# Dummy matmuls in the TensorE stalls between and inside the attention and MoE phases

A Trainium2 kernel in raw Bass, reviewed for correctness before it was run.

## The reference

~~~python
import numpy as np
import jax
import jax.numpy as jnp
def _softmax(x, axis=-1):
    return jax.nn.softmax(x, axis=axis)
def _gelu(x):
    return jax.nn.gelu(x, approximate=True)
def _silu(x):
    return jax.nn.silu(x)
def _sigmoid(x):
    return jax.nn.sigmoid(x)
def _layernorm(x, axis=-1, eps=1e-05):
    m = jnp.mean(x, axis=axis, keepdims=True)
    v = jnp.var(x, axis=axis, keepdims=True)
    return (x - m) / jnp.sqrt(v + eps)
def _scatter_add(tgt, idx, src, axis=0):
    return tgt.at[idx].add(src)
def _segment_sum(src, seg, n):
    return jax.ops.segment_sum(src, seg, n)
kernel_name = 'mk_sandwich_d2_jaxref_r8_40702d'
def setup_inputs(seed: int=0):
    np.random.seed(seed)
    _w = jnp.asarray
    def _L0_attn_setup():
        import jax, jax.numpy as jnp
        import numpy as np
        B, S, QD = (2, 512, 256)
        H, D = (32, 64)
        INNER = H * D
        key = jax.random.key(seed)
        ks = jax.random.split(key, 6)
        scale = 1.0 / np.sqrt(QD)
        return {'hidden_states': jax.random.normal(ks[0], (B, S, QD), dtype=jnp.float32), 'Wq': jax.random.normal(ks[1], (QD, INNER), dtype=jnp.float32) * scale, 'Wk': jax.random.normal(ks[2], (QD, INNER), dtype=jnp.float32) * scale, 'Wv': jax.random.normal(ks[3], (QD, INNER), dtype=jnp.float32) * scale, 'Wo': jax.random.normal(ks[4], (INNER, QD), dtype=jnp.float32) * (1.0 / np.sqrt(INNER)), 'bo': jax.random.normal(ks[5], (QD,), dtype=jnp.float32) * 0.01}
    _L0_attn_in = _L0_attn_setup()
    def _L0_ffn_setup():
        import jax, jax.numpy as jnp
        import numpy as np
        SEQ, BS, D, F, E = (128, 2, 256, 256, 8)
        key = jax.random.key(seed)
        ks = jax.random.split(key, 8)
        s = 0.02
        return {'hidden_states': jax.random.normal(ks[0], (SEQ, BS, D), jnp.float32), 'router_w': jax.random.normal(ks[1], (D, E), jnp.float32) * s, 'gate_w': jax.random.normal(ks[2], (E, D, F), jnp.float32) * s, 'up_w': jax.random.normal(ks[3], (E, D, F), jnp.float32) * s, 'down_w': jax.random.normal(ks[4], (E, F, D), jnp.float32) * s, 'shared_gate_w': jax.random.normal(ks[5], (D, F), jnp.float32) * s, 'shared_up_w': jax.random.normal(ks[6], (D, F), jnp.float32) * s, 'shared_down_w': jax.random.normal(ks[7], (F, D), jnp.float32) * s}
    _L0_ffn_in = _L0_ffn_setup()
    def _L1_attn_setup():
        import jax, jax.numpy as jnp
        import numpy as np
        D_MODEL = 256
        N_Q = 32
        N_KV = 8
        HEAD_DIM = D_MODEL // N_Q
        N_REP = N_Q // N_KV
        QKV_OUT = HEAD_DIM * (N_Q + 2 * N_KV)
        key = jax.random.key(seed)
        ks = jax.random.split(key, 6)
        s = 1.0 / np.sqrt(D_MODEL)
        x = jax.random.normal(ks[0], (2, 256, D_MODEL), dtype=jnp.float32)
        Wqkv = jax.random.normal(ks[1], (D_MODEL, QKV_OUT), dtype=jnp.float32) * s
        bqkv = jax.random.normal(ks[2], (QKV_OUT,), dtype=jnp.float32) * 0.02
        Wo = jax.random.normal(ks[3], (D_MODEL, D_MODEL), dtype=jnp.float32) * s
        bo = jax.random.normal(ks[4], (D_MODEL,), dtype=jnp.float32) * 0.02
        return {'x': x, 'Wqkv': Wqkv, 'bqkv': bqkv, 'Wo': Wo, 'bo': bo}
    _L1_attn_in = _L1_attn_setup()
    def _L1_ffn_setup():
        import jax, jax.numpy as jnp
        import numpy as np
        SEQ, BS, D, F, E = (128, 2, 256, 256, 8)
        key = jax.random.key(seed)
        ks = jax.random.split(key, 8)
        s = 0.02
        return {'hidden_states': jax.random.normal(ks[0], (SEQ, BS, D), jnp.float32), 'router_w': jax.random.normal(ks[1], (D, E), jnp.float32) * s, 'gate_w': jax.random.normal(ks[2], (E, D, F), jnp.float32) * s, 'up_w': jax.random.normal(ks[3], (E, D, F), jnp.float32) * s, 'down_w': jax.random.normal(ks[4], (E, F, D), jnp.float32) * s, 'shared_gate_w': jax.random.normal(ks[5], (D, F), jnp.float32) * s, 'shared_up_w': jax.random.normal(ks[6], (D, F), jnp.float32) * s, 'shared_down_w': jax.random.normal(ks[7], (F, D), jnp.float32) * s}
    _L1_ffn_in = _L1_ffn_setup()
    _d = {'L0_attn_hidden_states': _L0_attn_in['hidden_states'], 'L0_attn_Wq': _L0_attn_in['Wq'], 'L0_attn_Wk': _L0_attn_in['Wk'], 'L0_attn_Wv': _L0_attn_in['Wv'], 'L0_attn_Wo': _L0_attn_in['Wo'], 'L0_attn_bo': _L0_attn_in['bo'], 'L0_ffn_router_w': _L0_ffn_in['router_w'], 'L0_ffn_gate_w': _L0_ffn_in['gate_w'], 'L0_ffn_up_w': _L0_ffn_in['up_w'], 'L0_ffn_down_w': _L0_ffn_in['down_w'], 'L0_ffn_shared_gate_w': _L0_ffn_in['shared_gate_w'], 'L0_ffn_shared_up_w': _L0_ffn_in['shared_up_w'], 'L0_ffn_shared_down_w': _L0_ffn_in['shared_down_w'], 'L1_attn_Wqkv': _L1_attn_in['Wqkv'], 'L1_attn_bqkv': _L1_attn_in['bqkv'], 'L1_attn_Wo': _L1_attn_in['Wo'], 'L1_attn_bo': _L1_attn_in['bo'], 'L1_ffn_router_w': _L1_ffn_in['router_w'], 'L1_ffn_gate_w': _L1_ffn_in['gate_w'], 'L1_ffn_up_w': _L1_ffn_in['up_w'], 'L1_ffn_down_w': _L1_ffn_in['down_w'], 'L1_ffn_shared_gate_w': _L1_ffn_in['shared_gate_w'], 'L1_ffn_shared_up_w': _L1_ffn_in['shared_up_w'], 'L1_ffn_shared_down_w': _L1_ffn_in['shared_down_w']}
    _x0 = _d['L0_attn_hidden_states']
    _d['L0_attn_hidden_states'] = jax.random.normal(jax.random.fold_in(jax.random.key(seed), 1), (2, 512, 256), dtype=_x0.dtype)
    del _x0
    return _d
def reference(L0_attn_hidden_states, L0_attn_Wq, L0_attn_Wk, L0_attn_Wv, L0_attn_Wo, L0_attn_bo, L0_ffn_router_w, L0_ffn_gate_w, L0_ffn_up_w, L0_ffn_down_w, L0_ffn_shared_gate_w, L0_ffn_shared_up_w, L0_ffn_shared_down_w, L1_attn_Wqkv, L1_attn_bqkv, L1_attn_Wo, L1_attn_bo, L1_ffn_router_w, L1_ffn_gate_w, L1_ffn_up_w, L1_ffn_down_w, L1_ffn_shared_gate_w, L1_ffn_shared_up_w, L1_ffn_shared_down_w):
    def _L0_attn_ref(hidden_states, Wq, Wk, Wv, Wo, bo):
        import jax, jax.numpy as jnp
        import numpy as np
        B, S, QD = (2, 512, 256)
        H, D = (32, 64)
        INNER = H * D
        b, s, _ = hidden_states.shape
        def proj(W):
            return (hidden_states @ W).reshape(b, s, H, D).transpose(0, 2, 1, 3)
        q = jax.nn.relu(proj(Wq))
        k = jax.nn.relu(proj(Wk))
        v = proj(Wv)
        kv = jnp.einsum('bhsd,bhse->bhde', k, v)
        qkv = jnp.einsum('bhsd,bhde->bhse', q, kv)
        key_sum = k.sum(axis=2)
        normalizer = jnp.einsum('bhsd,bhd->bhs', q, key_sum)
        normalizer = jnp.clip(normalizer, 1e-06, None)[..., None]
        out = qkv / normalizer
        out = out.transpose(0, 2, 1, 3).reshape(b, s, INNER)
        return out @ Wo + bo
    def _L0_ffn_ref(hidden_states, router_w, gate_w, up_w, down_w, shared_gate_w, shared_up_w, shared_down_w):
        import jax, jax.numpy as jnp
        import numpy as np
        SEQ, BS, D, F, E = (128, 2, 256, 256, 8)
        S, B, Dm = hidden_states.shape
        x = hidden_states.reshape(-1, Dm)
        logits = x @ router_w
        expert_idx = jnp.argmax(logits, axis=-1)
        score = jax.nn.sigmoid(jnp.max(logits, axis=-1))
        xs = x * score[:, None]
        n_experts = router_w.shape[1]
        out = jnp.zeros_like(x)
        for e in range(n_experts):
            m = (expert_idx == e)[:, None]
            xe = jnp.where(m, xs, 0.0)
            h = jax.nn.silu(xe @ gate_w[e]) * (xe @ up_w[e])
            out = out + jnp.where(m, h @ down_w[e], 0.0)
        shared = jax.nn.silu(x @ shared_gate_w) * (x @ shared_up_w) @ shared_down_w
        return (out + shared).reshape(S, B, Dm)
    def _L1_attn_ref(x, Wqkv, bqkv, Wo, bo):
        import jax, jax.numpy as jnp
        import numpy as np
        D_MODEL = 256
        N_Q = 32
        N_KV = 8
        HEAD_DIM = D_MODEL // N_Q
        N_REP = N_Q // N_KV
        QKV_OUT = HEAD_DIM * (N_Q + 2 * N_KV)
        bsz, seqlen, _ = x.shape
        qkv = jnp.einsum('bsd,df->bsf', x, Wqkv) + bqkv
        q_end = HEAD_DIM * N_Q
        k_end = q_end + HEAD_DIM * N_KV
        q = qkv[..., :q_end].reshape(bsz, seqlen, N_Q, HEAD_DIM)
        k = qkv[..., q_end:k_end].reshape(bsz, seqlen, N_KV, HEAD_DIM)
        v = qkv[..., k_end:].reshape(bsz, seqlen, N_KV, HEAD_DIM)
        k = jnp.repeat(k, N_REP, axis=2)
        v = jnp.repeat(v, N_REP, axis=2)
        scores = jnp.einsum('bqhd,bkhd->bhqk', q, k) / np.sqrt(HEAD_DIM).astype(np.float32)
        attn = jax.nn.softmax(scores, axis=-1)
        out = jnp.einsum('bhqk,bkhd->bqhd', attn, v).reshape(bsz, seqlen, D_MODEL)
        return jnp.einsum('bsd,de->bse', out, Wo) + bo
    def _L1_ffn_ref(hidden_states, router_w, gate_w, up_w, down_w, shared_gate_w, shared_up_w, shared_down_w):
        import jax, jax.numpy as jnp
        import numpy as np
        SEQ, BS, D, F, E = (128, 2, 256, 256, 8)
        S, B, Dm = hidden_states.shape
        x = hidden_states.reshape(-1, Dm)
        logits = x @ router_w
        expert_idx = jnp.argmax(logits, axis=-1)
        score = jax.nn.sigmoid(jnp.max(logits, axis=-1))
        xs = x * score[:, None]
        n_experts = router_w.shape[1]
        out = jnp.zeros_like(x)
        for e in range(n_experts):
            m = (expert_idx == e)[:, None]
            xe = jnp.where(m, xs, 0.0)
            h = jax.nn.silu(xe @ gate_w[e]) * (xe @ up_w[e])
            out = out + jnp.where(m, h @ down_w[e], 0.0)
        shared = jax.nn.silu(x @ shared_gate_w) * (x @ shared_up_w) @ shared_down_w
        return (out + shared).reshape(S, B, Dm)
    x = L0_attn_hidden_states
    x = x + _layernorm(_L0_attn_ref(_layernorm(x, axis=-1), L0_attn_Wq, L0_attn_Wk, L0_attn_Wv, L0_attn_Wo, L0_attn_bo), axis=-1)
    x = x + _layernorm(_L0_ffn_ref(_layernorm(x, axis=-1), L0_ffn_router_w, L0_ffn_gate_w, L0_ffn_up_w, L0_ffn_down_w, L0_ffn_shared_gate_w, L0_ffn_shared_up_w, L0_ffn_shared_down_w), axis=-1)
    x = x + _layernorm(_L1_attn_ref(_layernorm(x, axis=-1), L1_attn_Wqkv, L1_attn_bqkv, L1_attn_Wo, L1_attn_bo), axis=-1)
    x = x + _layernorm(_L1_ffn_ref(_layernorm(x, axis=-1), L1_ffn_router_w, L1_ffn_gate_w, L1_ffn_up_w, L1_ffn_down_w, L1_ffn_shared_gate_w, L1_ffn_shared_up_w, L1_ffn_shared_down_w), axis=-1)
    return x
_drawn_inputs = setup_inputs
def setup_inputs(seed=0):
    import zlib
    import numpy as np
    out = dict(_drawn_inputs(seed))
    spreads = {}
    factors = {}
    for name, (base, spread) in spreads.items():
        noise = np.random.default_rng([zlib.crc32(name.encode()), seed]).standard_normal(out[name].shape)
        drawn = base * np.exp(spread * noise) if base else spread * noise
        out[name] = jnp.asarray(drawn.astype(out[name].dtype))
    for name, factor in factors.items():
        out[name] = (out[name] * factor).astype(out[name].dtype)
    return out
~~~

## The kernel before

This version passed the check below.

Parts that the change does not touch are left out, as marked.

~~~python
from contextlib import ExitStack
import concourse.bass as bass
from concourse import mybir
F32 = mybir.dt.float32
F32R = mybir.dt.float32r
BF16 = mybir.dt.bfloat16
I32 = mybir.dt.int32
U32 = mybir.dt.uint32
ALU = mybir.AluOpType
ACT = mybir.ActivationFunctionType
AX = mybir.AxisListType
P = 128
B, S, D = 2, 512, 256
NT = B * S // P
TB = S // P
KC = D // P
EPS = 1e-5
BLOCKS = 4
INNER = 2048
SL = 512
NS = INNER // SL
CH = SL // P
HC = 64
NORMS = SL // HC
E, F = 8, 256
FC = F // P
NR = NT + E - 1
NSF = 6
NXG = 8
NU = NT + NR
# ... lines 31 to 34 left out
NQ, NKV, HD = 32, 8, 8
GH = NQ // NKV
QKV = HD * (NQ + 2 * NKV)
KEND = HD * (NQ + NKV)
HW = 32
NKT = B * NKV // GH
Q_AT, K_AT, LO_AT = (0, 1), (0, 2), (2, 1)
MAXAT, MAXN = 3 * HD, 3
VW = 32
NG = B * NKV
SCALE = float(1.0 / HD ** 0.5)
def build(nc, a, out):
    ctx = ExitStack()
    with ctx:
        def sem(name):
            return ctx.enter_context(nc.semaphore(name))
# ... lines 51 to 60 left out
        LIMIT = nc.sbuf_usable_end
        ctx.enter_context(nc.sbuf_tensor("arena", [P, (LIMIT - base - 256) // 4], F32))
# ... lines 63 to 173 left out
        psum = ctx.enter_context(nc.psum_tensor("psum", [P, 8 * 512], F32))
        ps = [psum[:, i * 512:(i + 1) * 512] for i in range(8)]
        sorted_x = [nc.dram_tensor(f"sorted_x{l}", [NR * P, D + 2], F32).ap() for l in range(2)]
        routed_y = [nc.dram_tensor(f"routed_y{l}", [NR + B * S, D], F32).ap() for l in range(2)]
# ... lines 178 to 209 left out
        best_ready, score_ready, score_put = per_layer("best_ready"), per_layer("score_ready"), per_layer("score_put")
        scattered = per_layer("scattered")
        xg_loaded = [[sem(f"xg_loaded{l}_{i}") for i in range(NXG)] for l in range(2)]
        xgT_made, xgT_ready = per_layer("xgT_made"), per_layer("xgT_ready")
# ... lines 214 to 217 left out
        gathered = [[sem(f"gathered{l}_{t}") for t in range(0, NT, 2)] for l in range(2)]
        qkv_made, qkv_ready, turn_copied = (sem(n) for n in ("qkv_made", "qkv_ready", "turn_copied"))
        k_hi_made, q_hi_made, k_stacked, q_stacked = (per_layer(n) for n in ("k_hi_made", "q_hi_made", "k_stacked", "q_stacked"))
        l1_consts, l1_ordered = sem("l1_consts"), sem("l1_ordered")
        vals_ready = sem("vals_ready")
# ... lines 223 to 229 left out
        TURN_X = ((4, 5, 6, 7), (0, 1, 0, 1), (0, 1, 5, 6), (0, 1, 0, 1))
        block = ctx.enter_context(nc.Block())
        def split_mm(o, lhs, rhs, start, stop, **kw):
            nc.tensor.matmul(o, lhs[0], rhs[0], start=start, stop=False, **kw)
            nc.tensor.matmul(o, lhs[0], rhs[1], start=False, stop=False, **kw)
            return nc.tensor.matmul(o, lhs[1], rhs[0], start=False, stop=stop, **kw)
        HEAD = [("Q", 0, j) for j in range(2, CH)] + [("G", 0, c) for c in range(KC)]
        HEAD += [("S", 0, 0), ("Q", 1, 0), ("KV", 0, 0), ("Q", 1, 1), ("N", 0, 0), ("Q", 1, 2), ("Q", 1, 3)]
        HEAD += [("S", 1, 0), ("G", 1, 0), ("N", 1, 0), ("G", 1, 1), ("BC", 0, 0), ("KV", 1, 0)]
        TAIL = [("KVO", 0, 0), ("K+", 0, 0), ("BC", 0, 1), ("KVO", 0, 1), ("K+", 0, 1), ("BC", 0, 2),
# ... lines 240 to 243 left out
        STREAM = [(0, ("K", b, t)) for b in range(B) for t in range(TB)] + [(0, ("Q", 0, j)) for j in range(2)]
# ... lines 245 to 248 left out
        PRODUCTS = [x_ for x_ in STREAM if x_[1][0] != "OUT"]
        BY_ACT = [x_ for x_ in PRODUCTS if x_[1][0] in ("K", "G", "Q", "KVO")]
        BY_DVE = [x_ for x_ in PRODUCTS if x_[1][0] in ("K", "S", "KV", "N", "KVO", "BC")]
        BANKS = 4
# ... lines 253 to 293 left out
        def small_loads(sp):
# ... lines 295 to 299 left out
            for l in range(2):
                for i in range(NR):
                    load(sp, sorted_x[l][i * P:(i + 1) * P, 0:D], zeros[:], zeroed)
                sp.dma_start(sorted_x[l].rearrange("(r p) d -> p r d", p=P)[:, :, D:D + 2],
                             pad_no[:].bitcast(F32), allow_slow_non_contiguous=True).then_inc(zeroed, 16)
        SMALL = 16 * 4
        def shared_loads(sp, l):
# ... lines 307 to 314 left out
        def sp_moe(sp, l):
            pre = f"L{l}_ffn_"
            shared_loads(sp, l)
            sp.wait_ge(y_ready, (2 * l + 1) * NT)
            for e in range(E):
                for i, n in enumerate(("gate", "up")):
                    load(sp, w_gu[:, e, :, i * F:(i + 1) * F], a[f"{pre}{n}_w"][e].rearrange("(c p) f -> p c f", p=P),
                         moe_w[l])
                load(sp, w_d[:, e], a[f"{pre}down_w"][e].rearrange("(c p) f -> p c f", p=P), moe_w[l])
            sp.wait_ge(scattered[l], 16 * NT)
            def fetch(r):
                if r >= NXG:
# ... lines 327 to 339 left out
        N_CONSTS = 13
        def gpsimd_program(pool):
# ... lines 342 to 355 left out
            g.memset(mhalf[:], -0.5).then_inc(consts, 1)
            link(g.memset(ident[:], 0.0))
            g.affine_select(out=ident[:], in_=ident[:], compare_op=ALU.not_equal, fill=1.0, base=0,
                            pattern=[[-1, P]], channel_multiplier=1).then_inc(consts, 1)
            tables(pool, link)
# ... lines 361 to 373 left out
        def tables(pool, link):
# ... lines 375 to 379 left out
            g.affine_select(out=up_to[:], in_=up_to[:], compare_op=ALU.is_ge, fill=0.0, base=0,
                            pattern=[[1, E], [-1, E]], channel_multiplier=0).then_inc(consts, 1)
            kw = dict(channel_multiplier=0, allow_small_or_imprecise_dtypes=True)
            g.iota(rows_at[:], pattern=[[P, NT]], base=0, **kw).then_inc(consts, 1)
            g.iota(tile_no[:], pattern=[[1, 16]], base=0, **kw).then_inc(consts, 1)
# ... lines 385 to 392 left out
        def pool_rstd(pool, of, p, half):
            sl = slice(half * TB, (half + 1) * TB)
            n = 2 * p + half
            pool.wait_ge(consts, 3)
            pool.wait_ge(var_ready[of], 2 * (n + 1))
            nc.gpsimd.tensor_tensor(rstd[of][:, sl], var[of][:, sl], mhalf[:, sl], ALU.pow).then_inc(rstd_ready[of], 1)
            pool.wait_ge(rstd_ready[of], 2 * n + 1)
# ... lines 400 to 457 left out
        def pool_moe(pool, l):
# ... lines 459 to 470 left out
            for t in range(NT):
                g.indirect_dma_start(sorted_x[l][:, :], bass.IndirectOffsetOnAxis(ap=slot[:, t:t + 1], axis=0),
                                     xn_id[:, t, :], None).then_inc(scattered[l], 16)
            if l == 0:
                pool_l1(pool)
# ... lines 476 to 481 left out
        CASTS = 10
        def vector_program(dve):
# ... lines 484 to 494 left out
            dve.wait_ge(consts, 4)
            by_row = ident[:].rearrange("p (t q r) -> p r t q", t=TB, r=NORMS)
            v.tensor_reduce(pick_q[:], by_row[:, :, :, 0:2], AX.X, ALU.add).then_inc(const_casts, 1)
            v.tensor_reduce(lo_rows4[:], ident[:].rearrange("p (t r) -> p t r", t=TB)[:, :, NORMS:2 * NORMS], AX.X,
                            ALU.add).then_inc(const_casts, 1)
            dve.wait_ge(const_casts, 2)
# ... lines 501 to 509 left out
            def close_stats(of, half):
# ... lines 511 to 514 left out
                settle()
                v.tensor_scalar(var[of][:, sl], mv[:, sl, 1], EPS, None, ALU.add).then_inc(var_ready[of], 1)
                v.tensor_scalar(nmean[of][:, sl], mv[:, sl, 0], -1.0, None, ALU.mult).then_inc(var_ready[of], 1)
            def y_tiles(p, tiles, make_y):
                for t in tiles:
                    make_y(t)
                for t in tiles:
                    dve.wait_ge(y_ready, p * NT + t + 1)
                    tile_stats(y, t)
            sums_from = [0, 0]
# ... lines 525 to 569 left out
            def l0_y(t):
                dve.wait_ge(out_done, t // 2 + 1)
                v.tensor_tensor(y[:, t, :], acc[t // TB][t % TB // 2][:, t % 2 * D:(t % 2 + 1) * D], bo0[:],
                                ALU.add).then_inc(y_ready, 1)
            def first_batch(i):
                if i == 1:
# ... lines 576 to 671 left out
        def dve_moe(dve, link, l, normalise_x):
# ... lines 673 to 741 left out
            def moe_y(t):
                if t % 2 == 0:
                    dve.wait_ge(gathered[l][t // 2], 16)
                v.tensor_tensor(y[:, t, :], y[:, t, :], y_shared[:, t, :], ALU.add).then_inc(y_ready, 1)
            return moe_y
        def scalar_program(act):
            def turn(p, i):
                act.wait_ge(xT_made, 4 * p + i + 1)
                cols = slice(i * 256, (i + 1) * 256)
# ... lines 751 to 773 left out
            weight_hi("k", 0)
            turn(0, 0)
            turn(0, 1)
            normalise(0, 1)
            turn(0, 2)
            turn(0, 3)
            weight_hi("q", 0)
            for s, n in PRODUCTS:
# ... lines 782 to 805 left out
            normalise(1, 0)
            turn(1, 0)
            turn(1, 1)
            act_moe(act, 0, turn)
            nc.scalar.activation(warm[:], ones[:, 0:1], ACT.Exp)
            normalise(2, 0)
            turn(2, 0)
            turn(2, 1)
            act_l1(act, normalise, turn, complete)
            turn(3, 0)
            turn(3, 1)
            act_moe(act, 1, turn)
            complete(BLOCKS - 1)
        def act_moe(act, l, turn):
            def silu(u):
                act.wait_ge(gu_made[l], u + 1)
# ... lines 822 to 826 left out
            def copy_h(u):
                act.wait_ge(hT_made[l], u + 1)
                if u >= 2:
                    act.wait_ge(d_made[l], u - 1)
                nc.scalar.activation(hT[u % 2][:], ps[4 + u % 2][:, 0:F].rearrange("p (c n) -> p c n", c=FC),
                                     ACT.Copy).then_inc(hT_ready[l], 1)
            def copy_rows(r):
                act.wait_ge(xgT_made[l], r + 1)
                if r >= 2:
                    act.wait_ge(gu_made[l], NSF + r - 1)
                nc.scalar.activation(xgT[r % 2][:], ps[r % 2][:, 0:D].rearrange("p (c n) -> p c n", c=KC),
                                     ACT.Copy).then_inc(xgT_ready[l], 1)
            silu(0)
            silu(1)
            copy_h(0)
            turn(2 * l + 1, 2)
            turn(2 * l + 1, 3)
            copy_h(1)
            act.wait_ge(best_ready[l], 1)
            nc.scalar.activation(half_score[:], best[:], ACT.Tanh, scale=0.5).then_inc(score_ready[l], 1)
            silu(2)
            for i in range(3, NU + 1):
                if i < NU:
                    silu(i)
                copy_h(i - 1)
                for r in rows_at_unit(i):
                    copy_rows(r)
        def rows_at_unit(i):
            return [0, 1] if i == NSF - 1 else [i + 2 - NSF] if NSF <= i and i + 2 - NSF < NR else []
        def tensor_program(pe):
            mm = nc.tensor.matmul
            def turn_x(p, parts):
                if p == 0:
                    pe.wait_ge(consts, 4)
                for i in parts:
                    bank_no = TURN_X[p][i]
                    if bank_no in TURN_X[p][:i]:
                        pe.wait_ge(xT_ready, 4 * p + TURN_X[p].index(bank_no) + 1)
                    for t in (2 * i, 2 * i + 1):
                        pe.wait_ge(xn_ready[t // TB], TB * p + t % TB + 1)
                        for c in range(KC):
                            last = nc.tensor.transpose(ps[bank_no][:, c * 256 + t % 2 * P:c * 256 + (t % 2 + 1) * P],
                                                       xn[:, t, c * P:(c + 1) * P], ident[:])
                    last.then_inc(xT_made, 1)
            pe_l0(pe, turn_x)
            pe_moe(pe, 0, turn_x)
            pe_l1(pe, turn_x)
            pe_moe(pe, 1, turn_x)
        def pe_l0(pe, turn_x):
            mm = nc.tensor.matmul
            turn_x(0, range(2))
            def out_mm(s, b, t, j):
                o = acc[b][t // 2][:, t % 2 * D:(t % 2 + 1) * D]
                tok = slice(t * P, (t + 1) * P)
                return split_mm(o, (q_hi[b][:, j, tok], q_lo[b][:, j, tok]), (kvo_hi[b][:, j], kvo_lo[b][:, j]),
                                start=(s == 0 and j == 0 and t % 2 == 0), stop=(s == NS - 1 and j == CH - 1),
                                skip_group_check=True)
            for s, n in STREAM:
                kind, b, i = n
                if kind == "OUT":
                    if i % 2 == 0:
                        pe.wait_ge(dve_done, dve_through(s, ("KVO", b, i // 2)))
                    pe.wait_ge(q_lo_ready, (s * B + b) * CH + i + 1)
                    for t in range(TB):
                        last = out_mm(s, b, t, i)
                        if s == NS - 1 and i == CH - 1 and t % 2:
                            last.then_inc(out_done, 1)
                    continue
                pos = PRODUCTS.index((s, n))
                if pos >= BANKS:
                    before = PRODUCTS[pos - BANKS]
                    if before in BY_DVE:
                        pe.wait_ge(dve_done, dve_through(*before))
                    else:
                        pe.wait_ge(act_done, act_through(*before))
                pt = bank(s, n)
                if kind == "K":
                    if (s, b, i) == (0, 0, 1):
                        turn_x(0, range(2, 4))
                    if (b, i) == (0, 0):
                        pe.wait_ge(w_lo_ready["k"], s + 1)
                    if s == 0:
                        pe.wait_ge(xT_lo_ready, (b * TB + i) // 2 + 1)
                    tok = slice((b * TB + i) * P, (b * TB + i + 1) * P)
                    for c in range(KC):
                        last = split_mm(pt[:], (xT_hi[:, c, tok], xT_lo[:, c, tok]), (wk_hi[:, c], wk_lo[:, c]),
                                        c == 0, c == KC - 1)
                elif kind == "Q":
                    if (b, i) == (0, 0):
                        pe.wait_ge(w_lo_ready["q"], s + 1)
                    ch, tok = slice(i * P, (i + 1) * P), slice(b * S, (b + 1) * S)
                    for c in range(KC):
                        last = split_mm(pt[:], (wq_hi[:, c, ch], wq_lo[:, c, ch]), (xT_hi[:, c, tok], xT_lo[:, c, tok]),
                                        c == 0, c == KC - 1)
# ... lines 921 to 928 left out
                elif kind == "S":
                    pe.wait_ge(ksum_ready, s * B + b + 1)
                    for j in range(CH):
                        last = mm(pt[:, j * P:(j + 1) * P], ksum[b][:, j * P:(j + 1) * P], ones[:], start=True, stop=True)
                elif kind == "KV":
                    pe.wait_ge(w_loaded["v"], 16 * (s + 1))
                    pe.wait_ge(act_done, act_through(s, ("G", b, KC - 1)))
                    for j in range(CH):
                        for c in range(KC):
                            for h in range(2):
                                ch = slice(j * P + h * HC, j * P + (h + 1) * HC)
                                last = mm(pt[h * HC:(h + 1) * HC, j * HC:(j + 1) * HC], wv_f[:, c, ch], kx[:, c, ch],
                                          start=(c == 0), stop=(c == KC - 1), skip_group_check=True)
                elif kind == "N":
                    pe.wait_ge(dve_done, dve_through(s, ("S", b, 0)))
                    pe.wait_ge(act_done, act_through(s, ("Q", b, CH - 1)))
                    for j in range(CH):
                        for t in range(TB):
                            last = mm(pt[t * 32:(t + 1) * 32, 0:P], nk[b][:, j * 32:(j + 1) * 32],
                                      q[b][:, j, t * P:(t + 1) * P], start=(j == 0), stop=(j == CH - 1),
                                      skip_group_check=True)
                elif kind == "KVO":
                    pe.wait_ge(w_loaded["o"], 16 * (s + 1))
                    pe.wait_ge(dve_done, dve_through(s, ("KV", b, 0)))
                    for j in (2 * i, 2 * i + 1):
                        last = mm(pt[:, j % 2 * D:(j % 2 + 1) * D], kv[b][:, j], wo_f[:, j], start=True, stop=True)
                else:
                    pe.wait_ge(rec_ready, (s * B + b + 1) * TB)
                    if (s, b, i) == (0, 0, 0):
                        pe.wait_ge(const_casts, CASTS)
                    last = mm(pt[:], pick_r[:, i], rec2[b][:], start=True, stop=True)
                last.then_inc(product, 1)
        def pe_moe(pe, l, turn_x):
            mm = nc.tensor.matmul
            p = 2 * l + 1
            if l == 0:
                pe.wait_ge(small_loaded, SMALL)
            def logits(half):
                for j in (2 * half, 2 * half + 1):
                    pe.wait_ge(xT_ready, 4 * p + j + 1)
                    for c in range(KC):
                        last = mm(ps[7][j * 32:(j + 1) * 32, 0:2 * P], router[l][:, c], xT[:, c, j * 2 * P:(j + 1) * 2 * P],
                                  start=(c == 0), stop=(c == KC - 1), skip_group_check=True)
                if half:
                    last.then_inc(logits_made[l], 1)
            def turn_logits():
                pe.wait_ge(lgT_ready[l], 1)
                for i in range(2):
                    last = nc.tensor.transpose(ps[7][:, (2 + i) * P:(3 + i) * P], lgT[:, i * P:(i + 1) * P], ident[:])
                last.then_inc(logits_made[l], 1)
            def ranks():
                pe.wait_ge(hot_ready[l], 1)
                for t in range(NT):
                    o = ps[7][:, t * E:(t + 1) * E]
                    for j in range(t):
                        mm(o, onesb[:], hot[:, j], start=(j == 0), stop=False)
                    mm(o, below[:], hot[:, t], start=(t == 0), stop=True)
                for j in range(NT):
                    last = mm(ps[7][:, NT * E:(NT + 1) * E], onesb[:], hot[:, j], start=(j == 0), stop=(j == NT - 1))
# ... lines 988 to 1008 left out
            def turn_h(u):
                pe.wait_ge(h_ready[l], u + 1)
                if u >= 2:
                    pe.wait_ge(hT_ready[l], u - 1)
                for c in range(FC):
                    last = nc.tensor.transpose(ps[4 + u % 2][:, c * P:(c + 1) * P], h[u % 2][:, c * P:(c + 1) * P], ident[:])
                last.then_inc(hT_made[l], 1)
            def turn_rows(r):
                pe.wait_ge(xg_loaded[l][r % NXG], 16 * (r // NXG + 1))
                if r >= 2:
                    pe.wait_ge(xgT_ready[l], r - 1)
                for c in range(KC):
                    last = nc.tensor.transpose(ps[r % 2][:, c * P:(c + 1) * P], xg[r % NXG][:, c * P:(c + 1) * P], ident[:])
                last.then_inc(xgT_made[l], 1)
            def down(u):
                r = routed(u)
                pe.wait_ge(hT_ready[l], u + 1)
                if u == 1:
                    pe.wait_ge(rank_read[l], 1)
                elif u:
                    pe.wait_ge(yr_ready[l], u - 1)
                for c in range(FC):
                    w = shared_d[:, c] if r is None else w_d[:, bass.ds(experts[r], 1), c, :]
                    last = mm(ps[6 + u % 2][:, 0:D], hT[u % 2][:, c], w, start=(c == 0), stop=(c == FC - 1))
                last.then_inc(d_made[l], 1)
            experts = {}
            turn_x(p, range(2))
            pe.wait_ge(y_ready, p * NT)
            logits(0)
            gate_up(0)
            gate_up(1)
            turn_h(0)
            turn_x(p, range(2, 4))
            turn_h(1)
            down(0)
            logits(1)
            turn_logits()
            gate_up(2)
            ranks()
            for i in range(3, NU + 2):
                if i < NU:
                    gate_up(i)
                if i <= NU:
                    turn_h(i - 1)
                for r in rows_at_unit(i):
                    if r == 0:
                        pe.wait_ge(expert_ready[l], 1)
                    experts[r] = pe.value_load(expert[0:1, r:r + 1], min_val=0, max_val=E - 1)
                    turn_rows(r)
                down(i - 2)
        STEPS = NG * TB
        LAG = 6
        PROJ_AT = STEPS
        PROJ_BANK = [ps[2]] * TB + ps[TB:NT]
        QKV_BANK = (4, 5, 6, 7, 3, 4, 6, 6)
        QKV_AT = 4
        RING = 3
        HEADS2 = (2, 3, 0, 1)
        AV_BANK, TURN_BANK = 6, 7
        def s1_bank(c, j):
            return ps[(c * GH + j) % RING]
        def s2_no(d, j):
            return d * GH + HEADS2.index(j)
        def s2_bank(d, j):
            return ps[RING + s2_no(d, j) % RING]
        def turns_at(c):
            if c % TB == 0:
                what = ("o", (c - 12) // TB)
            elif c % TB == 1:
                what = ("q2", (c - 5) // TB)
            elif c % TB == 2:
                what = ("q1", c // TB + 1)
            else:
                what = ("k", (c + 5) // 16 if (c + 5) % 16 == 0 else NG)
            return [what] if 0 <= what[1] < (NKT if what[0] == "k" else NG) else []
        END = STEPS + LAG + 3
        FIRST = [("k", 0), ("q1", 0)]
        TURNS = FIRST + [x_ for c_ in range(END) for x_ in turns_at(c_)]
        BY_READER = {"act": [x_ for x_ in TURNS if x_[0] != "o"], "dve": [x_ for x_ in TURNS if x_[0] == "o"]}
        def turn_no(what):
            return TURNS.index(what) + 1
        def turn_bank(n):
            return ps[AV_BANK] if n == 0 else ps[TURN_BANK]
        def wait_read(eng, what):
            if what[0] == "o":
                eng.wait_ge(att_ready, BY_READER["dve"].index(what) + 1)
            else:
                eng.wait_ge(turn_copied, BY_READER["act"].index(what) + 1)
        def heads_of(ap, d=HD):
            return ap.rearrange("p (h d) -> p h d", d=d)
        def places(tile, b, t, at_):
            first, n = at_[0], 2 if at_ != LO_AT else 1
            step = at_[1] - at_[0] if n == 2 else 1
# ... lines 1102 to 1114 left out
        def act_l1(act, normalise, turn_copy, complete):
            def copy_turn(what):
                kind, n = what
                act.wait_ge(turned, turn_no(what))
                dst = kT[n] if kind == "k" else (qT1 if kind == "q1" else qT2)[n % 2]
                nc.scalar.activation(dst[:], turn_bank(TURNS.index(what)), ACT.Copy).then_inc(turn_copied, 1)
            def hi_parts(b, t):
                act.wait_ge(qkv_ready, b * TB + t + 1)
                stack_hi(nc.scalar, b, t, "k").then_inc(k_hi_made[b], 1)
                stack_hi(nc.scalar, b, t, "q").then_inc(q_hi_made[b], 1)
            act.wait_ge(l1_consts, L1_CONSTS)
            for t in range(TB):
                hi_parts(0, t)
            for what in FIRST:
                copy_turn(what)
            normalise(2, 1)
            for c in range(END):
# ... lines 1132 to 1136 left out
                n = (c - 12) // TB if c % TB == 0 and c >= 12 else -1
                if 0 <= n < NG:
                    act.wait_ge(av_done, (n + 1) * TB)
                    nc.scalar.activation(oT[:], ps[AV_BANK], ACT.Copy).then_inc(oT_ready, 1)
                if d >= 3 and d < STEPS:
                    act.wait_ge(av_done, d - 2)
                for i, j in enumerate(HEADS2):
                    if i == 2:
                        for what in turns_at(c):
                            if what[0] != "o":
                                copy_turn(what)
                    if 0 <= d < STEPS:
                        act.wait_ge(s2_made, s2_no(d, j) + 1)
# ... lines 1150 to 1154 left out
        def pool_l1_loop(pool, link):
            g = nc.gpsimd
            pool.wait_ge(l1_consts, L1_CONSTS)
            for t in range(TB):
                pool.wait_ge(q_hi_made[0], t + 1)
                stack_lo(g, 0, t, "q").then_inc(q_stacked[0], 1)
            def values(b):
                tiles = slice(b * TB, (b + 1) * TB)
# ... lines 1163 to 1165 left out
            def second_batch(t):
                pool.wait_ge(qkv_ready, TB + t + 1)
                stack_hi(g, 1, t, "k").then_inc(k_hi_made[1], 1)
                stack_hi(g, 1, t, "q").then_inc(q_hi_made[1], 1)
                pool.wait_ge(k_hi_made[1], t + 1)
                stack_lo(g, 1, t, "k").then_inc(k_stacked[1], 1)
                pool.wait_ge(q_hi_made[1], t + 1)
                stack_lo(g, 1, t, "q").then_inc(q_stacked[1], 1)
            for n in range(NG):
                if 2 <= n < 2 + TB:
                    second_batch(n - 2)
# ... lines 1177 to 1189 left out
        def pe_l1(pe, turn_x):
            mm = nc.tensor.matmul
            pe.wait_ge(l1_ordered, L1_ORDERED)
            def project_qkv(t):
                pe.wait_ge(xT_ready, 4 * 2 + t // 2 + 1)
                if t >= TB:
                    pe.wait_ge(qkv_ready, t if t == NT - 1 else TB)
                for c in range(KC):
                    last = mm(ps[QKV_BANK[t]][:, 0:QKV], xT[:, c, t * P:(t + 1) * P], wqkv[:, c],
                              start=(c == 0), stop=(c == KC - 1))
                last.then_inc(qkv_made, 1)
            def turn(what):
                n = TURNS.index(what)
                if n >= 2:
                    wait_read(pe, TURNS[n - 1])
                else:
                    pe.wait_ge(qkv_ready, TB)
                into = turn_bank(n)
                kind, i = what
                b, u = divmod(i, 2 if kind == "k" else NKV)
                if kind == "o":
# ... lines 1211 to 1213 left out
                else:
                    pe.wait_ge(q_stacked[b], TB)
                    if kind == "q2":
                        pe.wait_ge(max_ready, i + 1)
                for t in range(TB):
# ... lines 1219 to 1222 left out
                    else:
                        src = qs[b][:, t, GH * u:GH * (u + 1), :].rearrange("p h w -> p (h w)")
                    last = nc.tensor.transpose(into[:, t * P:(t + 1) * P], src, ident[:])
                last.then_inc(turned, 1)
            def scores1(c, i):
# ... lines 1228 to 1231 left out
                for j in (2 * i, 2 * i + 1):
# ... lines 1233 to 1235 left out
                    rows = slice(j * HW, (j + 1) * HW)
                    mm(s1_bank(c, j), qT1[n % 2][rows, t * P:(t + 1) * P], kT[n // GH][rows, :], start=True,
                       stop=True).then_inc(s1_made, 1)
            def scores2(d, i):
                n, kc = d // TB, d % TB
                if d == 0 and i == 0:
                    pe.wait_ge(qkv_ready, TB + 2)
                if kc == 0 and i == 0:
                    wait_read(pe, ("q2", n))
                for j in HEADS2[2 * i:2 * i + 2]:
# ... lines 1246 to 1248 left out
                    rows = slice(j * HW, (j + 1) * HW)
                    mm(s2_bank(d, j), kT[n // GH][rows, kc * P:(kc + 1) * P], qT2[n % 2][rows, :], start=True,
                       stop=True).then_inc(s2_made, 1)
            def weigh(d, half):
                n, kc = d // TB, d % TB
                pe.wait_ge(exp_ready, (d + 1) * GH)
                if half == 0 and kc == 0:
                    pe.wait_ge(vals_ready, n // NKV + 1)
                    if n == 0:
                        pe.wait_ge(qkv_ready, NT)
                    if n:
                        pe.wait_ge(oT_ready, n)
                cols = slice(half * S // 2, (half + 1) * S // 2)
                for j in range(GH):
                    last = mm(ps[AV_BANK][j * VW:(j + 1) * VW, cols], vals[:, n // NKV * TB + kc, n % NKV // GH * GH + j, :], pr[d % 3][:, j, cols],
                              start=(kc == 0 and half == 0), stop=(kc == TB - 1), skip_group_check=True)
                if half:
                    last.then_inc(av_done, 1)
            def turn_att(t):
                if t < TB:
                    pe.wait_ge(att_ready, NKV)
                    pe.wait_ge(max_read, GH * STEPS)
                    if t >= 2:
                        pe.wait_ge(att0_copied, t - 1)
                    into = ps[t % 2]
                else:
                    pe.wait_ge(att_ready, NG)
                    into = ps[t]
                for c in range(KC):
                    last = nc.tensor.transpose(into[:, c * P:(c + 1) * P], xn[:, t, c * P:(c + 1) * P], ident[:])
                last.then_inc(attT_made, 1)
            def project(t):
                if t < TB:
                    pe.wait_ge(att0_copied, t + 1)
                    if t:
                        pe.wait_ge(y_ready, 2 * NT + t)
                else:
                    pe.wait_ge(att1_copied, t - TB + 1)
                for c in range(KC):
                    last = mm(PROJ_BANK[t][:, 0:D], xT[:, c, t * P:(t + 1) * P], wo1[:, c],
                              start=(c == 0), stop=(c == KC - 1))
                last.then_inc(proj_made, 1)
            turn_x(2, range(2))
            for t in range(TB):
                project_qkv(t)
            for what in FIRST:
                turn(what)
            for c in range(END):
                d = c - LAG
                if c == 3:
                    turn_x(2, range(2, 4))
                if c < STEPS:
                    scores1(c, 0)
                if 0 <= d < STEPS:
                    scores2(d, 0)
                if 0 <= d - 2 < STEPS and (d - 2) % TB:
                    weigh(d - 2, 0)
                for what in turns_at(c):
                    turn(what)
                if c < STEPS:
                    scores1(c, 1)
                if 0 <= d < STEPS:
                    scores2(d, 1)
                if QKV_AT <= c < QKV_AT + TB:
                    project_qkv(TB + c - QKV_AT)
                if 0 <= d - 2 < STEPS:
                    if (d - 2) % TB == 0:
                        weigh(d - 2, 0)
                    weigh(d - 2, 1)
                if 0 <= c - PROJ_AT < TB:
                    turn_att(c - PROJ_AT)
                if 1 <= c - PROJ_AT <= TB:
                    project(c - PROJ_AT - 1)
            for t in range(TB, NT):
                turn_att(t)
            for t in range(TB, NT):
                project(t)
        def dve_l1(dve, link, mark, settle, y_tiles, close_stats, sum_x):
            v = nc.vector
            dve.wait_ge(l1_ordered, L1_ORDERED)
            dve.wait_ge(l1_consts, L1_CONSTS)
            def take(t):
                dve.wait_ge(qkv_made, t + 1)
                v.tensor_tensor(qkv[:, t, :], ps[QKV_BANK[t]][:, 0:QKV], bqkv[:], ALU.add).then_inc(qkv_ready, 1)
            def key_lo(t):
                dve.wait_ge(k_hi_made[0], t + 1)
                stack_lo(v, 0, t, "k").then_inc(k_stacked[0], 1)
            for t in range(TB):
                take(t)
                if t:
                    key_lo(t - 1)
            key_lo(TB - 1)
            def maximum(c, j):
                n, t = c // TB, c % TB
                dve.wait_ge(s1_made, c * GH + j + 1)
                if t == 0 and j == 0 and n >= 2:
                    dve.wait_ge(max_ready, n - 1)
                v.tensor_reduce(mx[n % 2][:, t, j:j + 1], s1_bank(c, j), AX.X, ALU.max, negate=True).then_inc(max_read, 1)
            def outputs(n):
                b, half, h_ = n // NKV, n % NKV // GH, n % GH
                dve.wait_ge(turned, turn_no(("o", n)))
                o = ps[TURN_BANK].rearrange("p (t h w) -> p t h w", t=TB, h=GH)
                link(v.reciprocal(dn[:], o[:, :, :, HD]))
                v.tensor_tensor(
                    xn[:, b * TB:(b + 1) * TB, :].rearrange("p t (s r h d) -> p t s r h d", s=2, r=GH, d=HD)[:, :, half, :, h_, :],
                    o[:, :, :, 0:HD], dn[:].unsqueeze(3).to_broadcast([P, TB, GH, HD]), ALU.mult).then_inc(att_ready, 1)
            def l1_y(t):
                dve.wait_ge(proj_made, t + 1)
                v.tensor_tensor(y[:, t, :], PROJ_BANK[t][:, 0:D], bo1[:], ALU.add).then_inc(y_ready, 1)
            def copy_att(t):
                dve.wait_ge(attT_made, t + 1)
                v.tensor_copy(xT[:, :, t * P:(t + 1) * P],
                              ps[t % 2][:, 0:D].rearrange("p (c n) -> p c n", c=KC)).then_inc(att0_copied, 1)
            for c in range(END):
                n = (c - 12) // TB if c % TB == 0 and c >= 12 else -1
                if c < STEPS:
                    for j in range(GH):
                        maximum(c, j)
                if QKV_AT <= c < QKV_AT + TB:
                    take(TB + c - QKV_AT)
                if 0 <= n < NG:
                    outputs(n)
                if 0 <= c - PROJ_AT < TB:
# ... lines 1372 to 1389 left out
        def _(eng):
            scalar_program(eng)
        @block.tensor
        def _(eng):
            tensor_program(eng)
_INS = ['L0_attn_hidden_states', 'L0_attn_Wq', 'L0_attn_Wk', 'L0_attn_Wv', 'L0_attn_Wo', 'L0_attn_bo',
# ... lines 1396 to 1399 left out
def kernel(**inputs):
# ... lines 1401 to 1405 left out
    for name in _INS:
        arr = np.ascontiguousarray(inputs[name])
        arrays[f"in_{name}"] = arr
        args[name] = nc.dram_tensor(f"in_{name}", arr.shape, mybir.dt.from_np(arr.dtype), kind="ExternalInput").ap()
    out = nc.dram_tensor("out_x", (B, S, D), F32, kind="ExternalOutput").ap()
# ... lines 1411 to 1414 left out
~~~

## The change

The change keeps the TensorE clock from dropping back to its cold rate while the engine waits for other engines. A helper `keep_warm(n, bank_no)` issues identity matmuls into a PSUM bank that is idle at that point, and nobody reads the result. The calls sit after L0 attention, after the first MoE layer, in the wait for the routed rows, at the start of L1 attention and around its final projection. Several are paced by semaphores that already mark progress, so the dummy work is spread over the stall.

~~~diff
--- before.py
+++ after.py
@@ -868,11 +868,19 @@
                             last = nc.tensor.transpose(ps[bank_no][:, c * 256 + t % 2 * P:c * 256 + (t % 2 + 1) * P],
                                                        xn[:, t, c * P:(c + 1) * P], ident[:])
                     last.then_inc(xT_made, 1)
             pe_l0(pe, turn_x)
+            keep_warm(14, 0)
             pe_moe(pe, 0, turn_x)
+            pe.wait_ge(y_ready, NT + 1)
+            keep_warm(30, 2)
+            pe.wait_ge(var_ready[0], 10)
+            keep_warm(8, 2)
             pe_l1(pe, turn_x)
             pe_moe(pe, 1, turn_x)
+        def keep_warm(n, bank_no):
+            for _ in range(n):
+                nc.tensor.matmul(ps[bank_no][:, 0:P], ident[:], ident[:], start=True, stop=True)
         def pe_l0(pe, turn_x):
             mm = nc.tensor.matmul
             turn_x(0, range(2))
             def out_mm(s, b, t, j):
@@ -1052,8 +1060,11 @@
                     turn_h(i - 1)
                 for r in rows_at_unit(i):
                     if r == 0:
                         pe.wait_ge(expert_ready[l], 1)
+                        for t in range(TB, NT):
+                            pe.wait_ge(scattered[l], 16 * (t + 1))
+                            keep_warm(5, 0)
                     experts[r] = pe.value_load(expert[0:1, r:r + 1], min_val=0, max_val=E - 1)
                     turn_rows(r)
                 down(i - 2)
         STEPS = NG * TB
@@ -1290,24 +1301,36 @@
                 last.then_inc(proj_made, 1)
             turn_x(2, range(2))
             for t in range(TB):
                 project_qkv(t)
-            for what in FIRST:
-                turn(what)
+            for t in range(TB):
+                pe.wait_ge(qkv_ready, t + 1)
+                keep_warm(4, 3)
+            turn(FIRST[0])
+            for t in range(TB):
+                pe.wait_ge(q_stacked[0], t + 1)
+                keep_warm(6, 3)
+            turn(FIRST[1])
             for c in range(END):
                 d = c - LAG
                 if c == 3:
                     turn_x(2, range(2, 4))
                 if c < STEPS:
                     scores1(c, 0)
+                if c < QKV_AT:
+                    keep_warm(4, 3)
                 if 0 <= d < STEPS:
                     scores2(d, 0)
                 if 0 <= d - 2 < STEPS and (d - 2) % TB:
                     weigh(d - 2, 0)
                 for what in turns_at(c):
+                    if what == ("o", NG - 1):
+                        keep_warm(6, 3)
                     turn(what)
                 if c < STEPS:
                     scores1(c, 1)
+                if c < QKV_AT:
+                    keep_warm(4, 3)
                 if 0 <= d < STEPS:
                     scores2(d, 1)
                 if QKV_AT <= c < QKV_AT + TB:
                     project_qkv(TB + c - QKV_AT)
@@ -1318,8 +1341,9 @@
                 if 0 <= c - PROJ_AT < TB:
                     turn_att(c - PROJ_AT)
                 if 1 <= c - PROJ_AT <= TB:
                     project(c - PROJ_AT - 1)
+            keep_warm(10, 3)
             for t in range(TB, NT):
                 turn_att(t)
             for t in range(TB, NT):
                 project(t)
~~~

## The check

The check is the build for the chip, then a run in the instruction-level simulator with its race detector on. The run must end, and the outputs must be finite and agree with the reference within bounds. The ways it can end:

A. it passes
B. a data race: two accesses to the same memory (SBUF, PSUM or DRAM) that nothing orders, a PSUM bank conflict among them
C. a semaphore race: a wait that different increments can meet, or an increment or clear that is not ordered with a wait and can change what the wait sees
D. deadlock or hang: instructions wait on each other for ever, whether the build finds the cycle, the simulator stops, or the run times out
E. NaN or inf turns up in an output or on the way
F. wrong values: finite, but they differ from the reference by more than the check allows
G. a read of memory that was never written or still holds another tile's data, or an access out of bounds
H. the build refuses the kernel: no space, an operand or instruction that the hardware rules do not allow, or a check of the builder such as low-precision accumulation
I. the chip stops the program with an error

## The review, before the run

The dummy products are never read, so the risks are overwriting a live bank, blocking TensorE on a late event, and the form of the new waits.

**Operands.** `ident[:]` is complete before TensorE uses it, because `turn_x(0, ...)` waits `consts, 4`. The output is 128 columns with `start=True, stop=True`, and no accumulation group is open in the chosen banks. Shape and values are fine.

**Bank 0 after `pe_l0`.** `TURN_X[0]` and the `y_ready, p * NT` wait before `logits(0)` place `acc` in banks 4–7 and the products in 0–3. The last OUT waits `q_lo_ready`, which follows DVE's reads of the final BC products. Earlier KVO reads are covered by `dve_done`. Safe, although `bank()` is not shown.

**Bank 2 after `pe_moe(0)`.** The visible MoE code uses banks 0/1, 4/5 and 6/7, so gate/up must use 2/3. With NU = 23, the last unit is 22, in bank 2. `turn_h(22)` waited `h_ready`, so its readers are finished.

**Waits there.** `y_ready >= NT + 1` needs the first `moe_y`, which the old `turn_x(2, ...)` needed too. `var_ready` grows by two per half. The value 10 is therefore phase 2, half 0, and x statistics reach it before `xn_ready`. If index 0 meant the y statistics it would deadlock, since those need the L1 projection; the value fits x.

**Bank 3 at the start of L1.** The first four `project_qkv` use banks 4–7, and the first two turns use 6 and 7. Bank 3 is first needed by `project_qkv(4)` at c = 4, and the warmers in the loop stop at c = 3. `qkv_ready` and `q_stacked[0]` each have one incrementing engine, reach four without the delayed turn, and were awaited in full before.

**Bank 3 at the end of L1.** The last score is number 255, and 255 % 3 = 0 puts it in bank 3. `weigh(63, ...)` at c = 71 waits `exp_ready >= 256`. The `("o", 15)` warmers run at c = 72, after that read. `turn_att` and `project` use banks 0, 1, 2 and 4–7. Safe.

**Bank 0 inside MoE.** The last reader is the copy of xT part 2. `logits(1)` waited `xT_ready` through part 3, and `turn_rows(0)` comes later in TensorE order. Safe.

**Least trusted: the `scattered` waits.** GpSimd issues eight scatters with no wait between them in the loop:

`for t in range(NT): g.indirect_dma_start(...).then_inc(scattered[l], 16)`

The only earlier wait shown is SP's `sp.wait_ge(scattered[l], 16 * NT)`, the full 128, which only all eight completions can produce. The new code waits `16 * (t + 1)` for t = 4..7: 80, 96, 112, 128. Only the last is unambiguous.

With up to eight DMAs in flight on one semaphore, 80 can be met by any five full completions or by partial increments from all eight. The Trainium skill's page "DMA: Bandwidth & Descriptors" says a later DMA's early engine completions can fill the count of an earlier one, and asks for one semaphore per in-flight slot. Issue from one GpSimd queue does not fix completion order.

The kernel follows that rule elsewhere. `gathered` has a semaphore per tile pair and `xg_loaded` one per buffer.

No data depends on the partial waits, so values would stay right: SP still waits for 128 before fetching. There is no deadlock, because `turn_rows(0)` already needed all scatters through `xg_loaded`. A detector that judges waits on semaphores would still object at 80. It would pass only if it treats scatters of one software queue as completing in order.

A repair is to wait only for `16 * NT`, or to pace the warmers by a compute semaphore.

Chances: A 33%, B 5%, C 54%, D 4%, E 0.5%, F 1%, G 0.5%, H 1.5%, I 0.5%.

Forecast: C.

## The result

The version failed with a semaphore race.

~~~text
SemaphoreRace: PE (I-6249) waits for semaphore $169 scattered0 >= 80, which can be met by Pool (I-638) (incremented it to 16), Pool (I-641) (incremented it to 32), Pool (I-644) (incremented it to 48), Pool (I-647) (incremented it to 64), Pool (I-650) (incremented it to 80) and also by Pool (I-647) (incremented it to 64), Pool (I-650) (incremented it to 80), Pool (I-653) (incremented it to 96), Pool (I-656) (incremented it to 112), Pool (I-659) (incremented it to 128): on hardware the wait may pass after either.
~~~

## The repair

A later version passed the same check. Against the failing version:

~~~diff
--- before.py
+++ after.py
@@ -1055,21 +1055,19 @@
             ranks()
             for i in range(3, NU + 2):
                 if i < NU:
                     gate_up(i)
                 if i <= NU:
                     turn_h(i - 1)
                 for r in rows_at_unit(i):
                     if r == 0:
                         pe.wait_ge(expert_ready[l], 1)
-                        for t in range(TB, NT):
-                            pe.wait_ge(scattered[l], 16 * (t + 1))
-                            keep_warm(5, 0)
+                        keep_warm(40, 0)
                     experts[r] = pe.value_load(expert[0:1, r:r + 1], min_val=0, max_val=E - 1)
                     turn_rows(r)
                 down(i - 2)
         STEPS = NG * TB
         LAG = 6
         PROJ_AT = STEPS
         PROJ_BANK = [ps[2]] * TB + ps[TB:NT]
         QKV_BANK = (4, 5, 6, 7, 3, 4, 6, 6)
         QKV_AT = 4
~~~

## Why

The fault is the paced wait inside `pe_moe`, before the first routed row is transposed:

`for t in range(TB, NT):` / `pe.wait_ge(scattered[l], 16 * (t + 1))` / `keep_warm(5, 0)`

With TB = 4 and NT = 8 the loop waits for 80, 96, 112 and 128. The semaphore is fed by `pool_moe`, which issues eight indirect scatters, each with `.then_inc(scattered[l], 16)`. No wait stands between them in that loop. All eight can be in flight together on one semaphore that ends at 128.

The wait for 80 was meant to say "scatters 0 to 4 have finished". It only says that 80 has been counted, which five full increments of 16 from any of the eight scatters can reach, and on a chip also partial increments from more of them. The message gives two sets of five:

- The first set is I-638, I-641, I-644, I-647 and I-650, which bring the count to 16, 32, 48, 64 and 80.
- The second set is I-647, I-650, I-653, I-656 and I-659, labelled with in-order values 64 to 128.

The two lists together name eight Pool instructions, one per trip of `for t in range(NT)`. The second set is therefore the last five scatters finishing before the first three. Nothing orders the completions, so the meaning of the wait is not fixed. The name `scattered0` puts it in layer 0, and 80 is the t = 4 trip, the first of the four waits.

By the same count, 96 and 112 are ambiguous: six or seven of eight. The run reports only the first. A wait for 128 needs every increment, so it has one meaning. SP already has that wait, `sp.wait_ge(scattered[l], 16 * NT)`, in the version that passed before the change and in the one that passed after it.

The repair deletes the inner loop with its four waits and issues `keep_warm(40, 0)` after `expert_ready`. Deleting the waits is what removes the error. It is a cure and does not merely hide the report, because no data hung on those waits. The dummy product in bank 0 is never read, and the routed rows reach TensorE through `xg_loaded`, behind SP's wait for the full 128. After the repair TensorE no longer waits on `scattered` in the code shown.

The number 40 in place of four times five has nothing to do with the race. It replaces pacing by a fixed burst.

The other additions stay as they were in the passing version. These include the waits on `y_ready`, `var_ready[0]`, `qkv_ready` and `q_stacked[0]`, and the warmers in banks 0, 2 and 3. They had no part in the failure.

Keeping only a wait for `16 * NT` before the warmers would also remove the ambiguous values, but it would put the warmers after the scatters, with only the fetch of the rows left to cover (not run). The evidence does not show whether 40 dummies fill the stall, or whether the clock stays warm.

## On a chip

A chip could pass the wait early or on other scatters than the five intended: the Trainium skill's page "DMA: Bandwidth & Descriptors" says that DMAs in flight on one semaphore can fill each other's count. In this kernel that would only shift when the dummy matmuls run. By the code, their result is unread and SP still waits for all 128 before it fetches rows, so no wrong values follow from it.

## The review in hindsight

The review forecast C and named the right wait and the right value. The deciding step was setting the new intermediate counts against the issue loop: "The new code waits `16 * (t + 1)` for t = 4..7: 80, 96, 112, 128. Only the last is unambiguous." It then noted that "80 can be met by any five full completions", of which the tool's two lists are two cases.

Comparing with `gathered` and `xg_loaded` supported this, since the kernel elsewhere gives such DMAs separate semaphores. So did the remark that SP's existing wait asks only for the full 128.

The doubt it left open about this wait was whether the checker treats scatters issued from one queue as finishing in order. The message answers that: it accepts the last five as a set that can meet the wait.

Its suggested repairs were a single wait for `16 * NT` or a compute semaphore. The repair that ran dropped the wait altogether, which the review's own finding that "No data depends on the partial waits" already allowed.

## What to carry to other kernels

When a change adds a wait on an existing DMA semaphore, count how many DMAs can be in flight on it before the wait passes. With no wait between them, any value above the count already known complete and below the total they reach can be met by different subsets or by partial increments, even if all were issued by one engine in order. A semaphore that was sound for a single wait on the full count is not thereby a progress counter. A wait used only for pacing is judged like any other, so pace on something with one meaning or drop the wait.
